# A change to a kernel

A Trainium2 kernel in raw Bass. Each change is traced through the code before it is run; then its result is given, and at the end why.

## The kernel

This version passes the check below.

~~~python
from contextlib import ExitStack
import concourse.bass as bass
from concourse import mybir
P = 128
ALU = mybir.AluOpType
ACT = mybir.ActivationFunctionType
F32 = mybir.dt.float32
F32R = mybir.dt.float32r
F16 = mybir.dt.float16
I32 = mybir.dt.int32
def dlrm_tower(nc, x, ids, tables, w_top1, b_top1, w_top2, b_top2, w_top3, out):
    batch, dim = x.shape
    n_tables = len(tables)
    feats = n_tables + 1
    hidden1, hidden2 = w_top2.shape
    pairs = feats * (feats - 1) // 2
    assert dim == P and feats <= 32 and w_top1.shape[0] == 2 * dim + pairs
    HALVES = 2
    UNITS = 2
    TILES = HALVES * UNITS
    UNIT = HALVES * P
    BLOCK = TILES * P
    BLOCKS = batch // BLOCK
    LANES = 4
    SLOT = P // LANES
    GCOLS = feats - 1
    QUADS = P // LANES
    FILL = 4
    GR_BANKS = QUADS // FILL
    COL_BANKS = -(-GCOLS // FILL)
    PAIR_CHUNKS = 3
    PCH = pairs // PAIR_CHUNKS
    assert PCH * PAIR_CHUNKS == pairs and PCH <= P
    N1, N2 = hidden1 // P, hidden2 // P
    pair_at = [g * feats - g * (g + 1) // 2 for g in range(GCOLS)]
    HOT = 6
    hot = sorted(sorted(range(n_tables), key=lambda f: (tables[f].shape[0], -f))[:HOT])
    cold = [f for f in range(n_tables) if f not in hot]
    DUOS = HOT // 2
    VOCAB = tables[hot[0]].shape[0]
    CHUNKS = -(-VOCAB // P)
    VP = VOCAB // CHUNKS
    assert VP * CHUNKS == VOCAB and VOCAB <= 2048 and all(tables[f].shape[0] == VOCAB for f in hot)
    in_rows = [0] + [f + 1 for f in cold]
    ROW_BANKS = -(-len(in_rows) // FILL)
    TP = DUOS + HALVES * ROW_BANKS
    ROWS_AT = (2 * DUOS, 2 * DUOS + ROW_BANKS)
    IDS_AT = DUOS - TP
    GR = HALVES * GR_BANKS
    gathers = [[k for k in range(FILL * b, min(FILL * b + FILL, len(in_rows))) if k > 0] for b in range(ROW_BANKS)]
    GATHERED = [16 * len(group) for group in gathers]
    PT = COL_BANKS + PAIR_CHUNKS
    MM = N1 + N2 + 1
    RING = 4
    AHEAD = RING - 1
    STEPS = DUOS * CHUNKS
    assert HOT % 2 == 0 and UNITS * TP % 2 == 0 and GR % 2 == 0 and STEPS % RING == 0 and AHEAD < CHUNKS
    GROWS = (LANES - 1) * SLOT + feats - 1
    def plan(first, last, u):
        steps = []
        def some(of, n=1):
            for _ in range(min(n, len(of))):
                steps.append(of.pop(0))
        gram0, gram1 = ([("gram", h, k) for k in range(GR_BANKS)] for h in range(HALVES))
        rows0, rows1 = ([("rows", h, k) for k in range(ROW_BANKS)] for h in range(HALVES))
        columns = [("columns", k, 0) for k in range(COL_BANKS)]
        packed_pairs = [("pairs", c, 0) for c in range(PAIR_CHUNKS)]
        if last:
            with_x = [("open1", n, 0) for n in range(N1)]
            with_pairs = [("more1", n, c) for c in range(PAIR_CHUNKS) for n in range(N1)]
            some(rows1)
            some(gram0, 2)
            some(rows1)
            steps.append(("commit", 0, 0))
            while rows1:
                some(gram0, 3)
                some(with_x)
                some(rows1)
            some(gram1, GR_BANKS)
            some(columns, COL_BANKS)
            some(packed_pairs, PAIR_CHUNKS)
            some(with_pairs, len(with_pairs))
            assert not (gram0 or with_x)
            return steps + [("wide2", c, 0) for c in range(N1)] + [("wide3", 0, 0)]
        hots = [("hot", d, c) for d in range(DUOS) for c in range(CHUNKS)]
        ids_ = [("ids", d, 0) for d in range(DUOS)]
        mlp = [("layer1", n, 0) for n in range(N1)] + [("layer2", n, 0) for n in range(N2)]
        mlp += [("weigh3", 0, 0), ("layer3", 0, 0)]
        if first or u == 0:
            mlp = packed_pairs = []
        if first or u == 1:
            columns = []
        if first and u == 0:
            gram0 = gram1 = rows1 = []
        steps.append(("lead", 0, 0))
        for s in range(GR_BANKS):
            some(packed_pairs)
            some(hots, -(-(len(hots) - ROW_BANKS) // (GR_BANKS - s)))
            some(gram0)
            if s % 2 == 1 and not packed_pairs:
                some(mlp)
        for s in range(ROW_BANKS):
            some(rows1)
            some(hots)
            if s == ROW_BANKS // 2:
                some(mlp)
        some(ids_)
        for s in range(GR_BANKS):
            some(gram1)
            if s == 0 and u == 0 and not first:
                steps.append(("commit", 0, 0))
            some(ids_)
            if s % 2 == 1:
                some(mlp)
            if u == 1 and not first and s >= 2:
                some(rows0)
        if first and u == 1:
            steps.append(("split_w1", 0, 0))
        while columns:
            some(rows0)
            some(columns)
        some(rows0, len(rows0))
        assert not (hots or mlp or packed_pairs or ids_ or gram0 or gram1 or rows1)
        return steps
    def runs(features):
        found, at = [], 0
        while at < len(features):
            n = 1
            while at + n < len(features) and features[at + n] - features[at + n - 1] == features[at + min(1, n)] - features[at]:
                n += 1
            found.append((at, features[at], features[at + 1] - features[at] if n > 1 else 1, n))
            at += n
        return found
    with ExitStack() as ctx:
        def sb(name, shape, dt=F32):
            return ctx.enter_context(nc.sbuf_tensor(name, shape, dt))
        def banks(name):
            return [ctx.enter_context(nc.psum_tensor(f"{name}{s}", [P, 512], F32)) for s in range(2)]
        def sem(name):
            return ctx.enter_context(nc.semaphore(name))
        index_both = sb("index", [P, HALVES, n_tables], I32)
        index = [index_both[:, s, :] for s in range(HALVES)]
        hot_all = sb("hot_all", [P, batch // P + 2 * HALVES, HOT], F16)
        hot_ids = [sb(f"hot_ids{s}", [P, HALVES, HOT], F16) for s in range(UNITS)]
        ids_cols = sb("ids_cols", [P, DUOS, 2 * UNIT], F16)
        onehot = sb("onehot", [P, RING, 2 * UNIT], F32R)
        high = sb("high", [P, HOT, CHUNKS, P], F32R)
        low = sb("low", [P, HOT, CHUNKS, P], F32R)
        rows = [sb(f"rows{s}", [P, len(in_rows), P]) for s in range(HALVES)]
        feat = sb("feat", [P, TILES, P, SLOT])
        x_high = sb("x_high", [P, BLOCK], F32R)
        x_low = sb("x_low", [P, BLOCK], F32R)
        gram = sb("gram", [P, GCOLS, P])
        packed = sb("packed", [P, LANES, pairs])
        pair_high = sb("pair_high", [P, PAIR_CHUNKS, BLOCK], F32R)
        pair_low = sb("pair_low", [P, PAIR_CHUNKS, BLOCK], F32R)
        h1 = sb("h1", [P, N1, BLOCK])
        h2 = packed[:].rearrange("q j p -> q (j p)")[:, 0:N2 * BLOCK].rearrange("p (c b) -> p c b", c=N2)
        w1x_high = sb("w1x_high", [P, hidden1], F32R)
        w1x_low = sb("w1x_low", [P, hidden1], F32R)
        w1p_high = sb("w1p_high", [P, PAIR_CHUNKS, hidden1], F32R)
        w1p_low = sb("w1p_low", [P, PAIR_CHUNKS, hidden1], F32R)
        w2 = sb("w2", [P, N1, hidden2])
        y = h1[0:1, 0, :]
        small = sb("small", [P, N2 + N1 + N2 + CHUNKS])
        w3, b1, b2 = small[:, 0:N2], small[:, N2:N2 + N1], small[:, N2 + N1:2 * N2 + N1]
        ones = feat[:, 0, 0, feats:feats + 1]
        row_of = small[:, 2 * N2 + N1:]
        ident = sb("ident", [P, P])
        ident16 = sb("ident16", [P, P], F16)
        raw = [h1[:, 2 * s:2 * s + 2, :].rearrange("p n b -> p (n b)").rearrange("p (c d) -> p c d", d=P)
               for s in range(2)]
        w1p = h1[:, 0:PAIR_CHUNKS, 0:hidden1]
        spare = packed[:].rearrange("q j p -> q (j p)")
        all_index = spare[:, 0:batch // P * n_tables].bitcast(I32).rearrange("p (t f) -> p t f", f=n_tables)
        row_of_int = spare[:, batch // P * n_tables:batch // P * n_tables + CHUNKS].bitcast(I32)
        w1x, w1x_again = spare[:, 0:hidden1], spare[:, hidden1:2 * hidden1]
        tp = banks("tp")
        ht = banks("ht")
        gr = banks("gr")
        cm = banks("cm")
        wide = ht + cm
        weights_landed = sem("weights_landed")
        raw_landed = [sem(f"raw_landed{s}") for s in range(2)]
        high_ready = sem("high_ready")
        low_ready = sem("low_ready")
        w1x_summed = sem("w1x_summed")
        w1_ready = sem("w1_ready")
        ident16_ready = sem("ident16_ready")
        ident_zeroed = sem("ident_zeroed")
        ident_ready = sem("ident_ready")
        row_of_made = sem("row_of_made")
        row_of_ready = sem("row_of_ready")
        feat_padded = sem("feat_padded")
        index_landed = [sem(f"index_landed{s}") for s in range(HALVES)]
        all_index_landed = sem("all_index_landed")
        hot_all_ready = sem("hot_all_ready")
        pair_high_ready = sem("pair_high_ready")
        w1_landed = sem("w1_landed")
        w1_high_ready = sem("w1_high_ready")
        x_high_ready = sem("x_high_ready")
        x_landed = [sem(f"x_landed{s}") for s in range(HALVES)]
        rows_landed = [[sem(f"rows_landed{s}_{k}") for k in range(ROW_BANKS)] for s in range(HALVES)]
        hot_ids_ready = sem("hot_ids_ready")
        tp_full = sem("tp_full")
        tp_taken = sem("tp_taken")
        onehot_ready = sem("onehot_ready")
        onehot_used = sem("onehot_used")
        ht_taken = sem("ht_taken")
        gr_full = sem("gr_full")
        gr0_taken = sem("gr0_taken")
        gr1_taken = sem("gr1_taken")
        pt_full = sem("pt_full")
        pt_taken = sem("pt_taken")
        weighed = sem("weighed")
        mm_full = sem("mm_full")
        mm_taken = sem("mm_taken")
        tile_begun = sem("tile_begun")
        x_committed = sem("x_committed")
        y_stored = sem("y_stored")
        WEIGHTS = 16 * 4
        W1 = 16 * 3
        block = ctx.enter_context(nc.Block())
        def peeled(eng, body):
            body(0)
            with eng.Fori(1, BLOCKS) as i:
                body(i)
            body(BLOCKS)
        def pt(i):
            return tp + gr if isinstance(i, int) and i == BLOCKS - 1 else cm
        def first(i):
            return isinstance(i, int) and i == 0
        def last(i):
            return isinstance(i, int) and i == BLOCKS
        @block.sync
        def _(sp):
            def load_unit(i, u):
                n = UNITS * i + u
                start = i * BLOCK + u * UNIT
                for h in range(HALVES):
                    if not (first(i) and u == 0):
                        sp.wait_ge(tp_full, TP * (n - 1) + ROWS_AT[h] + ROW_BANKS)
                    sp.dma_start(index[h], ids[bass.ds(start + h * P, P), :]).then_inc(index_landed[h], 16)
                    sp.dma_start(rows[h][:, 0, :], x[bass.ds(start + h * P, P), :]).then_inc(x_landed[h], 16)
            def load_raw(t):
                s = t % 2
                if t >= 2:
                    sp.wait_ge(low_ready, t - 1)
                sp.dma_start(raw[s][0:VP], tables[hot[t]].rearrange("(p c) d -> p c d", c=CHUNKS)) \
                    .then_inc(raw_landed[s], 16)
            def load_w1():
                sp.wait_ge(low_ready, HOT)
                sp.dma_start(w1p[0:PCH], w_top1[P:P + pairs, :].rearrange("(c p) n -> p c n", p=PCH)) \
                    .then_inc(w1_landed, 16)
                sp.wait_ge(hot_all_ready, 1)
                sp.dma_start(w1x, w_top1[0:P, :]).then_inc(w1_landed, 16)
                sp.dma_start(w1x_again, w_top1[P + pairs:2 * P + pairs, :]).then_inc(w1_landed, 16)
            def load_weights():
                sp.dma_start(w2[:], w_top2.rearrange("(c p) n -> p c n", p=P)).then_inc(weights_landed, 16)
                with nc.allow_non_contiguous_dma(reason="a few hundred words, once"):
                    sp.dma_start(w3, w_top3.rearrange("(c p) o -> p (c o)", p=P)).then_inc(weights_landed, 16)
                    sp.dma_start(b1, b_top1.rearrange("(c p) -> p c", p=P)).then_inc(weights_landed, 16)
                    sp.dma_start(b2, b_top2.rearrange("(c p) -> p c", p=P)).then_inc(weights_landed, 16)
            def body(i):
                if last(i):
                    return
                for u in range(UNITS):
                    load_unit(i, u)
                    if first(i) and u == 0:
                        for t in range(HOT):
                            load_raw(t)
                            if t == 1:
                                load_weights()
                        load_w1()
            peeled(sp, body)
        @block.gpsimd
        def _(pool):
            def constants():
                nc.gpsimd.memset(ident[:], 0.0).then_inc(ident_zeroed, 1)
                pool.wait_ge(ident_zeroed, 1)
                nc.gpsimd.affine_select(out=ident[:], in_=ident[:], compare_op=ALU.not_equal, fill=1.0, base=0,
                                        pattern=[[-1, P]], channel_multiplier=1).then_inc(ident_ready, 1)
                nc.gpsimd.iota(row_of_int, pattern=[[1, CHUNKS]], base=0, channel_multiplier=CHUNKS) \
                    .then_inc(row_of_made, 1)
            def body(i):
                if first(i):
                    constants()
                if last(i):
                    return
                for u in range(UNITS):
                    n = UNITS * i + u
                    for h in range(HALVES):
                        pool.wait_ge(index_landed[h], 16 * (n + 1))
                        if not (first(i) and u == 0):
                            pool.wait_ge(tp_full, TP * (n - 1) + ROWS_AT[h] + ROW_BANKS)
                        pool.sem_inc(tile_begun, 1)
                        for landed, group in zip(rows_landed[h], gathers):
                            for k in group:
                                f = cold[k - 1]
                                nc.gpsimd.indirect_dma_start(
                                    rows[h][:, k, :], None, tables[f][:, :],
                                    bass.IndirectOffsetOnAxis(ap=index[h][:, f:f + 1], axis=0)) \
                                    .then_inc(landed, 16)
            peeled(pool, body)
        @block.tensor
        def _(pe):
            def tp_bank(i, u, k):
                if not (first(i) and TP * u + k < 2):
                    pe.wait_ge(tp_taken, TP * (UNITS * i + u) + k - 1)
                return tp[(TP * u + k) % 2]
            def spread_ids(i, u, k, d):
                to = tp_bank(i, u, k)
                for e in range(2):
                    for h in range(HALVES):
                        at = (e * HALVES + h) * P
                        t = 2 * d + e
                        ins = nc.tensor.matmul(to[:, at:at + P], hot_ids[(u + (k >= DUOS)) % UNITS][:, h, t:t + 1].to_broadcast([P, P]),
                                               ident16[:], start=True, stop=True)
                ins.then_inc(tp_full, 1)
            def turn_rows(i, u, h, k):
                n = UNITS * i + u
                if k == 0:
                    pe.wait_ge(x_landed[h], 16 * (n + 1))
                pe.wait_ge(rows_landed[h][k], GATHERED[k] * (n + 1))
                to = tp_bank(i, u, ROWS_AT[h] + k)
                for r in range(FILL * k, min(FILL * k + FILL, len(in_rows))):
                    at = (r - FILL * k) * P
                    ins = nc.tensor.transpose(to[:, at:at + P], rows[h][:, r, :], ident[:])
                ins.then_inc(tp_full, 1)
            def look_up(i, u, d, c):
                n = UNITS * i + u
                if c == 0 and not (first(i) and u == 0 and d < 2):
                    pe.wait_ge(ht_taken, DUOS * n + d - 1)
                if c == 0 and first(i) and u == 0:
                    pe.wait_ge(low_ready, 2 * d + 2)
                pe.wait_ge(onehot_ready, STEPS * n + CHUNKS * d + c + 1)
                for e in range(2):
                    t = 2 * d + e
                    to = ht[(DUOS * u + d) % 2][:, e * UNIT:(e + 1) * UNIT]
                    moving = onehot[0:VP, (CHUNKS * d + c) % RING, e * UNIT:(e + 1) * UNIT]
                    nc.tensor.matmul(to, high[0:VP, t, c, :], moving, start=(c == 0 and e == 0), stop=False,
                                     skip_group_check=True)
                    ins = nc.tensor.matmul(to, low[0:VP, t, c, :], moving, start=False, stop=(c == CHUNKS - 1),
                                           skip_group_check=True)
                ins.then_inc(onehot_used, 1)
            def gram_bank(i, u, h, k):
                n = UNITS * i + u
                if k == 0:
                    pe.wait_ge(tp_taken, TP * n + ROWS_AT[h] + ROW_BANKS)
                    if h == 0:
                        pe.wait_ge(ht_taken, DUOS * (n + 1))
                m = GR * n + GR_BANKS * h + k
                if not (first(i) and u == 0 and h == 0 and k < 2):
                    pe.wait_ge((gr0_taken, gr1_taken)[k % 2], GR // 2 * n + (GR_BANKS * h + k) // 2)
                for q in range(FILL):
                    b = LANES * (FILL * k + q)
                    items = feat[:, HALVES * u + h, b:b + LANES, :]
                    ins = nc.tensor.matmul(gr[k % 2][0:GROWS, q * LANES * GCOLS:(q + 1) * LANES * GCOLS],
                                           items.rearrange("d j f -> d (j f)")[:, 1:1 + GROWS],
                                           items[:, :, 0:GCOLS], start=True, stop=True)
                ins.then_inc(gr_full, 1)
            def turn_columns(i, k):
                if k == 0:
                    pe.wait_ge(gr0_taken, GR // 2 * UNITS * (i + 1))
                    pe.wait_ge(gr1_taken, GR // 2 * UNITS * (i + 1))
                if k >= len(pt(i)):
                    pe.wait_ge(pt_taken, PT * i + k + 1 - len(pt(i)))
                for g in range(FILL * k, min(FILL * k + FILL, GCOLS)):
                    at = (g - FILL * k) * P
                    ins = nc.tensor.transpose(pt(i)[k % len(pt(i))][:, at:at + GROWS], gram[0:GROWS, g, :],
                                              ident[0:GROWS, 0:GROWS])
                ins.then_inc(pt_full, 1)
            def turn_pairs(i, c):
                k = COL_BANKS + c
                if c == 0:
                    pe.wait_ge(pt_taken, PT * i + COL_BANKS)
                else:
                    pe.wait_ge(pt_taken, PT * i + k + 1 - len(pt(i)))
                for j in range(LANES):
                    ins = nc.tensor.transpose(pt(i)[k % len(pt(i))][0:PCH, j * P:(j + 1) * P],
                                              packed[:, j, c * PCH:(c + 1) * PCH], ident[:])
                ins.then_inc(pt_full, 1)
            def mm_bank(i, k):
                if k == 0:
                    pe.wait_ge(pt_taken, PT * (i + 1) - 1)
                elif k >= 2:
                    pe.wait_ge(mm_taken, MM * i + k - 1)
                return cm[(PT + k) % 2]
            def layer1(i, n):
                to = mm_bank(i, n)
                if n == 0:
                    pe.wait_ge(x_committed, i + 1)
                    pe.wait_ge(w1_ready, 2)
                    pe.wait_ge(weights_landed, WEIGHTS)
                cols = slice(n * P, (n + 1) * P)
                parts = [(w1x_high[:, cols], w1x_low[:, cols], x_high[:], x_low[:])]
                parts += [(w1p_high[0:PCH, c, cols], w1p_low[0:PCH, c, cols], pair_high[0:PCH, c, :],
                           pair_low[0:PCH, c, :]) for c in range(PAIR_CHUNKS)]
                for c, (w_high, w_low, high_, low_) in enumerate(parts):
                    if n == 0 and c == 1:
                        pe.wait_ge(pt_taken, PT * (i + 1))
                    nc.tensor.matmul(to[:], w_high, high_, start=(c == 0), stop=False)
                    nc.tensor.matmul(to[:], w_high, low_, start=False, stop=False)
                    ins = nc.tensor.matmul(to[:], w_low, high_, start=False, stop=(c == PAIR_CHUNKS))
                ins.then_inc(mm_full, 1)
            def layer1_part(i, n, part):
                if n == 0:
                    if part == 0:
                        pe.wait_ge(x_committed, i + 1)
                        pe.wait_ge(mm_taken, MM * i)
                        pe.wait_ge(ht_taken, DUOS * UNITS * (i + 1))
                    else:
                        pe.wait_ge(pt_taken, PT * i + COL_BANKS + part)
                to, cols = wide[n], slice(n * P, (n + 1) * P)
                if part == 0:
                    w_high, w_low, high_, low_ = w1x_high[:, cols], w1x_low[:, cols], x_high[:], x_low[:]
                else:
                    w_high, w_low = w1p_high[0:PCH, part - 1, cols], w1p_low[0:PCH, part - 1, cols]
                    high_, low_ = pair_high[0:PCH, part - 1, :], pair_low[0:PCH, part - 1, :]
                nc.tensor.matmul(to[:], w_high, high_, start=(part == 0), stop=False)
                nc.tensor.matmul(to[:], w_high, low_, start=False, stop=False)
                ins = nc.tensor.matmul(to[:], w_low, high_, start=False, stop=(part == PAIR_CHUNKS))
                if part == PAIR_CHUNKS:
                    ins.then_inc(mm_full, 1)
            def layer2_wide(i, c):
                pe.wait_ge(mm_taken, MM * i + c + 1)
                for n in range(N2):
                    ins = nc.tensor.matmul(gr[n][:], w2[:, c, n * P:(n + 1) * P], h1[:, c, :],
                                           start=(c == 0), stop=(c == N1 - 1))
                    if c == N1 - 1:
                        ins.then_inc(mm_full, 1)
            def layer2(i, n):
                to = mm_bank(i, N1 + n)
                if n == 0:
                    pe.wait_ge(mm_taken, MM * i + N1)
                for c in range(N1):
                    ins = nc.tensor.matmul(to[:], w2[:, c, n * P:(n + 1) * P], h1[:, c, :],
                                           start=(c == 0), stop=(c == N1 - 1))
                ins.then_inc(mm_full, 1)
            def layer3(i):
                to = mm_bank(i, N1 + N2)
                pe.wait_ge(weighed, N2 * (i + 1))
                nc.tensor.matmul(to[0:1, :], ones, h2[:, 0, :], start=True, stop=True).then_inc(mm_full, 1)
            def layer3_wide(i):
                to = mm_bank(i, N1 + N2)
                for c in range(N2):
                    pe.wait_ge(mm_taken, MM * i + N1 + c + 1)
                    ins = nc.tensor.matmul(to[0:1, :], w3[:, c:c + 1], h2[:, c, :], start=(c == 0), stop=(c == N2 - 1))
                ins.then_inc(mm_full, 1)
            def body(i):
                if first(i):
                    pe.wait_ge(ident_ready, 1)
                    pe.wait_ge(ident16_ready, 1)
                    pe.wait_ge(feat_padded, 1)
                    pe.wait_ge(hot_ids_ready, 1)
                    for d in range(DUOS):
                        spread_ids(0, 0, d, d)
                for u in range(1 if last(i) else UNITS):
                    for what, a, b in plan(first(i), last(i), u):
                        if what == "ids":
                            if a == 0:
                                pe.wait_ge(hot_ids_ready, UNITS * i + u + 2)
                            spread_ids(i, u, DUOS + a, a)
                        elif what == "rows":
                            if a == 0:
                                turn_rows(i, u, a, b)
                            else:
                                turn_rows(i - (u == 0), (u + 1) % UNITS, a, b)
                        elif what == "hot":
                            look_up(i, u, a, b)
                        elif what == "gram":
                            gram_bank(i - (u == 0), (u + 1) % UNITS, a, b)
                        elif what == "columns":
                            turn_columns(i - 1, a)
                        elif what == "pairs":
                            turn_pairs(i - 1, a)
                        elif what == "layer1":
                            layer1(i - 1, a)
                        elif what == "open1":
                            layer1_part(i - 1, a, 0)
                        elif what == "more1":
                            layer1_part(i - 1, a, b + 1)
                        elif what == "layer2":
                            layer2(i - 1, a)
                        elif what == "wide2":
                            layer2_wide(i - 1, a)
                        elif what == "layer3":
                            layer3(i - 1)
                        elif what == "wide3":
                            layer3_wide(i - 1)
            peeled(pe, body)
        @block.scalar
        def _(act):
            def pick_ids(n, u):
                nc.scalar.copy(hot_ids[u][:], hot_all[:, bass.ds(HALVES * n, HALVES), :]).then_inc(hot_ids_ready, 1)
            def take_high(d):
                for t in (2 * d, 2 * d + 1):
                    act.wait_ge(raw_landed[t % 2], 16 * (t // 2 + 1))
                    nc.scalar.copy(high[0:VP, t], raw[t % 2][0:VP]).then_inc(high_ready, 1)
            def take_ids(i, u, k, d):
                n = UNITS * i + u
                act.wait_ge(tp_full, TP * n + k + 1)
                if d == 0 and k >= DUOS:
                    act.wait_ge(onehot_ready, STEPS * (n + 1))
                nc.scalar.copy(ids_cols[:, d, :], tp[(TP * u + k) % 2][:]).then_inc(tp_taken, 1)
            def take_rows(i, u, h, k):
                n = UNITS * i + u
                m = ROWS_AT[h] + k
                t = HALVES * u + h
                features = in_rows[FILL * k:FILL * k + FILL]
                act.wait_ge(tp_full, TP * n + m + 1)
                src = tp[(TP * u + m) % 2]
                if k == 0:
                    if t == 0 and not first(i):
                        act.wait_ge(x_committed, i)
                    if h == 0 and not first(i):
                        act.wait_ge(gr_full, GR * (n - 1))
                for at, f, step, count in runs(features):
                    to = feat[:, t, :, f:f + step * (count - 1) + 1:step]
                    ins = nc.scalar.copy(to.rearrange("d b f -> d f b"),
                                         src[:, at * P:(at + count) * P].rearrange("d (f b) -> d f b", b=P))
                ins.then_inc(tp_taken, 1)
            def take_looked_up(i, u, d):
                n = UNITS * i + u
                act.wait_ge(onehot_used, STEPS * n + CHUNKS * (d + 1))
                if d == 0 and not first(i):
                    act.wait_ge(gr_full, GR * (n - 1))
                a, b = hot[2 * d] + 1, hot[2 * d + 1] + 1
                for h in range(HALVES):
                    ins = nc.scalar.copy(feat[:, HALVES * u + h, :, a:b + 1:b - a].rearrange("d b e -> d e b"),
                                         ht[(DUOS * u + d) % 2][:].rearrange("d (e h b) -> d e h b", e=2, h=HALVES)
                                         [:, :, h, :])
                ins.then_inc(ht_taken, 1)
            def take_gram(i, u, h, k):
                act.wait_ge(gr_full, GR * (UNITS * i + u) + GR_BANKS * h + k + 1)
                quad = (HALVES * u + h) * QUADS + FILL * k
                for j in range(LANES):
                    part = slice(j * SLOT, j * SLOT + feats - 1)
                    src = gr[k % 2][part, 0:FILL * LANES * GCOLS].rearrange("p (q j g) -> p q j g", q=FILL, j=LANES)
                    ins = nc.scalar.copy(gram[part, :, quad:quad + FILL].rearrange("p g q -> p q g"), src[:, :, j, :])
                ins.then_inc(gr1_taken, 1)
            def take_pairs_high(i, c):
                k = COL_BANKS + c
                act.wait_ge(pt_full, PT * i + k + 1)
                nc.scalar.copy(pair_high[0:PCH, c, :], pt(i)[k % len(pt(i))][0:PCH, :]).then_inc(pair_high_ready, 1)
            def split_w1_high():
                act.wait_ge(w1_landed, W1)
                nc.scalar.copy(w1p_high[0:PCH], w1p[0:PCH]).then_inc(w1_high_ready, 1)
                act.wait_ge(w1x_summed, 1)
                nc.scalar.copy(w1x_high[:], w1x).then_inc(w1_high_ready, 1)
            def relu(i, k, to, bias, bank=None):
                act.wait_ge(mm_full, MM * i + k + 1)
                nc.scalar.activation(to, (bank or cm[(PT + k) % 2])[:], ACT.Relu, bias=bias).then_inc(mm_taken, 1)
            def give_y(i):
                act.wait_ge(mm_full, MM * (i + 1))
                nc.scalar.copy(y.rearrange("o (q j) -> o j q", j=LANES),
                               cm[(PT + N1 + N2) % 2][0:1, :].rearrange("o (j q) -> o j q", j=LANES)).then_inc(mm_taken, 1)
                act.wait_ge(mm_taken, MM * (i + 1))
                act.dma_start(out[bass.ds(i * BLOCK, BLOCK), :].rearrange("b o -> o b"), y).then_inc(y_stored, 16)
            def body(i):
                if first(i):
                    act.dma_start(all_index, ids.rearrange("(t p) f -> p t f", p=P)).then_inc(all_index_landed, 16)
                    act.wait_ge(hot_all_ready, 1)
                    for u in range(UNITS):
                        pick_ids(u, u)
                    take_high(0)
                    for d in range(DUOS):
                        take_ids(0, 0, d, d)
                for u in range(1 if last(i) else UNITS):
                    for what, a, b in plan(first(i), last(i), u):
                        if what == "ids":
                            take_ids(i, u, DUOS + a, a)
                            if a == DUOS - 1:
                                pick_ids(UNITS * i + u + 2, u)
                        elif what == "rows":
                            if a == 0:
                                take_rows(i, u, a, b)
                            else:
                                take_rows(i - (u == 0), (u + 1) % UNITS, a, b)
                        elif what == "hot" and b == 0 and first(i) and u == 0 and a + 1 < DUOS:
                            take_high(a + 1)
                        elif what == "hot" and b == CHUNKS - 1:
                            take_looked_up(i, u, a)
                        elif what == "gram" and b % 2 == 1:
                            take_gram(i - (u == 0), (u + 1) % UNITS, a, b)
                        elif what == "split_w1":
                            split_w1_high()
                        elif what == "pairs":
                            take_pairs_high(i - 1, a)
                        elif what == "layer1":
                            relu(i - 1, a, h1[:, a, :], b1[:, a:a + 1])
                        elif what == "more1" and b == PAIR_CHUNKS - 1:
                            relu(i - 1, a, h1[:, a, :], b1[:, a:a + 1], wide[a])
                        elif what == "wide2" and a == N1 - 1:
                            for n in range(N2):
                                relu(i - 1, N1 + n, h2[:, n, :], b2[:, n:n + 1], gr[n])
                        elif what == "layer2":
                            relu(i - 1, N1 + a, h2[:, a, :], b2[:, a:a + 1])
                        elif what in ("layer3", "wide3"):
                            give_y(i - 1)
                    if (u == UNITS - 1 or last(i)) and not first(i):
                        act.wait_ge(y_stored, 16 * i)
            peeled(act, body)
        @block.vector
        def _(dve):
            def take_low(d):
                for t in (2 * d, 2 * d + 1):
                    dve.wait_ge(high_ready, t + 1)
                    nc.vector.tensor_tensor(low[0:VP, t], raw[t % 2][0:VP], high[0:VP, t].bitcast(F32),
                                            ALU.subtract).then_inc(low_ready, 1)
            def split_w1():
                dve.wait_ge(w1_landed, W1)
                nc.vector.tensor_tensor(w1x, w1x, w1x_again, ALU.add).then_inc(w1x_summed, 1)
                dve.wait_ge(w1_high_ready, 1)
                nc.vector.tensor_tensor(w1p_low[0:PCH], w1p[0:PCH], w1p_high[0:PCH].bitcast(F32),
                                        ALU.subtract).then_inc(w1_ready, 1)
                dve.wait_ge(w1_high_ready, 2)
                nc.vector.tensor_tensor(w1x_low[:], w1x, w1x_high[:].bitcast(F32), ALU.subtract).then_inc(w1_ready, 1)
            def make_onehot(i, u, m):
                n = UNITS * i + u
                d, c = divmod(m, CHUNKS)
                if c == 0:
                    if first(i) and u == 0:
                        dve.wait_ge(tp_taken, d + 1)
                    else:
                        dve.wait_ge(tp_taken, TP * n + IDS_AT + d + 1)
                if not (first(i) and u == 0 and m < RING):
                    dve.wait_ge(onehot_used, STEPS * n + m - RING + 1)
                nc.vector.tensor_scalar(onehot[0:VP, m % RING, :], ids_cols[0:VP, d, :], row_of[0:VP, c:c + 1], None,
                                        ALU.is_equal).then_inc(onehot_ready, 1)
            def take_gram(i, u, h, k):
                dve.wait_ge(gr_full, GR * (UNITS * i + u) + GR_BANKS * h + k + 1)
                quad = (HALVES * u + h) * QUADS + FILL * k
                for j in range(LANES):
                    part = slice(j * SLOT, j * SLOT + feats - 1)
                    src = gr[k % 2][part, 0:FILL * LANES * GCOLS].rearrange("p (q j g) -> p q j g", q=FILL, j=LANES)
                    ins = nc.vector.tensor_copy(gram[part, :, quad:quad + FILL].rearrange("p g q -> p q g"),
                                                src[:, :, j, :])
                ins.then_inc(gr0_taken, 1)
            def commit_x(i):
                dve.wait_ge(tp_taken, TP * (UNITS * i - 1) + ROWS_AT[1] + 1)
                block_x = feat[:, :, :, 0].rearrange("d t (q j) -> d t q j", j=LANES)
                high_, low_ = (part[:].rearrange("d (j t q) -> d t q j", j=LANES, t=TILES) for part in (x_high, x_low))
                nc.vector.tensor_copy(high_, block_x).then_inc(x_high_ready, 1)
                dve.wait_ge(x_high_ready, i)
                nc.vector.tensor_tensor(low_, block_x, high_.bitcast(F32), ALU.subtract).then_inc(x_committed, 1)
            def take_columns(i, k):
                dve.wait_ge(pt_full, PT * i + k + 1)
                for g in range(FILL * k, min(FILL * k + FILL, GCOLS)):
                    at = (g - FILL * k) * P
                    src = pt(i)[k % len(pt(i))][:, at:at + P].rearrange("q (j f) -> q j f", j=LANES)
                    ins = nc.vector.tensor_copy(packed[:, :, pair_at[g]:pair_at[g] + feats - 1 - g],
                                                src[:, :, g:feats - 1])
                ins.then_inc(pt_taken, 1)
            def take_pairs(i, c):
                k = COL_BANKS + c
                dve.wait_ge(pt_full, PT * i + k + 1)
                dve.wait_ge(pair_high_ready, PAIR_CHUNKS * i + c + 1)
                nc.vector.tensor_tensor(pair_low[0:PCH, c, :], pt(i)[k % len(pt(i))][0:PCH, :], pair_high[0:PCH, c, :].bitcast(F32),
                                        ALU.subtract).then_inc(pt_taken, 1)
            def weigh3(i):
                dve.wait_ge(mm_taken, MM * i + N1 + 1)
                nc.vector.tensor_scalar(h2[:, 0, :], h2[:, 0, :], w3[:, 0:1], None, ALU.mult).then_inc(weighed, 1)
                dve.wait_ge(weighed, N2 * i + 1)
                dve.wait_ge(mm_taken, MM * i + N1 + 2)
                nc.vector.scalar_tensor_tensor(h2[:, 0, :], h2[:, 1, :], w3[:, 1:2], h2[:, 0, :], ALU.mult, ALU.add) \
                    .then_inc(weighed, 1)
            def body(i):
                if first(i):
                    nc.vector.memset(feat[:, :, :, feats:SLOT], 1.0).then_inc(feat_padded, 1)
                    dve.wait_ge(row_of_made, 1)
                    nc.vector.tensor_copy(row_of, row_of_int).then_inc(row_of_ready, 1)
                    dve.wait_ge(row_of_ready, 1)
                    dve.wait_ge(ident_ready, 1)
                    nc.vector.tensor_copy(ident16[:], ident[:]).then_inc(ident16_ready, 1)
                    nc.vector.memset(hot_all[:, batch // P:, :], 0.0)
                    dve.wait_ge(all_index_landed, 16)
                    for at, f, step, count in runs(hot):
                        ins = nc.vector.tensor_copy(hot_all[:, 0:batch // P, at:at + count],
                                                    all_index[:, :, f:f + step * (count - 1) + 1:step])
                    ins.then_inc(hot_all_ready, 1)
                    take_low(0)
                for u in range(1 if last(i) else UNITS):
                    for what, a, b in plan(first(i), last(i), u):
                        if what == "lead" and not last(i):
                            for m in range(AHEAD):
                                make_onehot(i, u, m)
                        elif what == "hot":
                            m = CHUNKS * a + b
                            if first(i) and u == 0 and b == CHUNKS // 2 and a + 1 < DUOS:
                                take_low(a + 1)
                            if m + AHEAD < STEPS:
                                make_onehot(i, u, m + AHEAD)
                        elif what == "gram" and b % 2 == 0:
                            take_gram(i - (u == 0), (u + 1) % UNITS, a, b)
                        elif what == "columns":
                            take_columns(i - 1, a)
                        elif what == "pairs":
                            take_pairs(i - 1, a)
                        elif what == "commit":
                            commit_x(i)
                        elif what == "weigh3":
                            weigh3(i - 1)
                        elif what == "split_w1":
                            split_w1()
            peeled(dve, body)
def kernel(**inputs):
    import numpy as _np
    import concourse.bacc as _bacc
    from concourse import mybir as _mybir
    from concourse.bass_utils import run_bass_kernel_spmd as _run
    nc = _bacc.Bacc("TRN2", target_bir_lowering=False, num_devices=1)
    arrays, dram = {}, {}
    for name, value in inputs.items():
        a = _np.ascontiguousarray(value)
        arrays[f"in_{name}"] = a
        dram[name] = nc.dram_tensor(f"in_{name}", a.shape, _mybir.dt.from_np(a.dtype), kind="ExternalInput").ap()
    tables = [dram[f"tbl_{n}"] for n in range(dram["ids"].shape[1])]
    batch = dram["ids"].shape[0]
    out = nc.dram_tensor("out_y", (batch, 1), _mybir.dt.float32, kind="ExternalOutput").ap()
    dlrm_tower(nc, dram["r_dense_features"], dram["ids"], tables, dram["W_top1"], dram["b_top1"],
               dram["W_top2"], dram["b_top2"], dram["W_top3"], out)
    r = _run(nc, [arrays], core_ids=[0])
    return r.results[0]["out_y"]
~~~

## The check

Each version is built for the chip and then run in the instruction-level simulator with its race detector on. The run must end, and the outputs must be finite and agree with the reference within bounds. A version can fail by a data race, a semaphore race, a deadlock, NaN or inf, wrong values, a read of memory that it has not written, or a refusal by the build. The simulator fills memory that was never written with NaN and refuses most reads of bytes that still belong to an earlier tile.

## Change 1, to the kernel above

~~~diff
--- before.py
+++ after.py
@@ -76,6 +76,8 @@
                 some(gram0, 3)
                 some(with_x)
                 some(rows1)
+            some(gram1, 1)
+            steps.append(("split_w2", 0, 0))
             some(gram1, GR_BANKS)
             some(columns, COL_BANKS)
             some(packed_pairs, PAIR_CHUNKS)
@@ -179,6 +181,10 @@
         ht = banks("ht")
         gr = banks("gr")
         cm = banks("cm")
+        over_high, over_low = (part[:].rearrange("p t c d -> p (t c d)") for part in (high, low))
+        w2_high, w2_low = (part[:, 0:N1 * hidden2].rearrange("p (c n) -> p c n", c=N1) for part in (over_high, over_low))
+        h1_high, h1_low = (part[:, N1 * hidden2:N1 * (hidden2 + BLOCK)].rearrange("p (c b) -> p c b", c=N1)
+                           for part in (over_high, over_low))
         wide = ht + cm
         weights_landed = sem("weights_landed")
         raw_landed = [sem(f"raw_landed{s}") for s in range(2)]
@@ -212,6 +218,10 @@
         gr1_taken = sem("gr1_taken")
         pt_full = sem("pt_full")
         pt_taken = sem("pt_taken")
+        w2_high_ready = sem("w2_high_ready")
+        w2_ready = sem("w2_ready")
+        h1_made = sem("h1_made")
+        h1_ready = sem("h1_ready")
         weighed = sem("weighed")
         mm_full = sem("mm_full")
         mm_taken = sem("mm_taken")
@@ -228,6 +238,8 @@
             body(BLOCKS)
         def pt(i):
             return tp + gr if isinstance(i, int) and i == BLOCKS - 1 else cm
+        def gram_banks(i, h):
+            return gr + tp if isinstance(i, int) and i == BLOCKS - 1 and h == 1 else gr
         def first(i):
             return isinstance(i, int) and i == 0
         def last(i):
@@ -349,13 +361,15 @@
                     pe.wait_ge(tp_taken, TP * n + ROWS_AT[h] + ROW_BANKS)
                     if h == 0:
                         pe.wait_ge(ht_taken, DUOS * (n + 1))
-                m = GR * n + GR_BANKS * h + k
+                ring = gram_banks(i, h)
+                to = ring[k % len(ring)]
+                more = len(ring) - 2
                 if not (first(i) and u == 0 and h == 0 and k < 2):
-                    pe.wait_ge((gr0_taken, gr1_taken)[k % 2], GR // 2 * n + (GR_BANKS * h + k) // 2)
+                    pe.wait_ge((gr0_taken, gr1_taken)[k % 2], GR // 2 * n + (GR_BANKS * h + k - min(more, k // 2 * 2)) // 2)
                 for q in range(FILL):
                     b = LANES * (FILL * k + q)
                     items = feat[:, HALVES * u + h, b:b + LANES, :]
-                    ins = nc.tensor.matmul(gr[k % 2][0:GROWS, q * LANES * GCOLS:(q + 1) * LANES * GCOLS],
+                    ins = nc.tensor.matmul(to[0:GROWS, q * LANES * GCOLS:(q + 1) * LANES * GCOLS],
                                            items.rearrange("d j f -> d (j f)")[:, 1:1 + GROWS],
                                            items[:, :, 0:GCOLS], start=True, stop=True)
                 ins.then_inc(gr_full, 1)
@@ -423,10 +437,14 @@
                 if part == PAIR_CHUNKS:
                     ins.then_inc(mm_full, 1)
             def layer2_wide(i, c):
-                pe.wait_ge(mm_taken, MM * i + c + 1)
+                pe.wait_ge(w2_ready, 1)
+                pe.wait_ge(h1_ready, c + 1)
                 for n in range(N2):
-                    ins = nc.tensor.matmul(gr[n][:], w2[:, c, n * P:(n + 1) * P], h1[:, c, :],
-                                           start=(c == 0), stop=(c == N1 - 1))
+                    cols = slice(n * P, (n + 1) * P)
+                    nc.tensor.matmul(gr[n][:], w2_high[:, c, cols], h1_high[:, c, :], start=(c == 0), stop=False)
+                    nc.tensor.matmul(gr[n][:], w2_high[:, c, cols], h1_low[:, c, :], start=False, stop=False)
+                    ins = nc.tensor.matmul(gr[n][:], w2_low[:, c, cols], h1_high[:, c, :],
+                                           start=False, stop=(c == N1 - 1))
                     if c == N1 - 1:
                         ins.then_inc(mm_full, 1)
             def layer2(i, n):
@@ -536,7 +554,7 @@
                 quad = (HALVES * u + h) * QUADS + FILL * k
                 for j in range(LANES):
                     part = slice(j * SLOT, j * SLOT + feats - 1)
-                    src = gr[k % 2][part, 0:FILL * LANES * GCOLS].rearrange("p (q j g) -> p q j g", q=FILL, j=LANES)
+                    src = gram_banks(i, h)[k % len(gram_banks(i, h))][part, 0:FILL * LANES * GCOLS].rearrange("p (q j g) -> p q j g", q=FILL, j=LANES)
                     ins = nc.scalar.copy(gram[part, :, quad:quad + FILL].rearrange("p g q -> p q g"), src[:, :, j, :])
                 ins.then_inc(gr1_taken, 1)
             def take_pairs_high(i, c):
@@ -590,7 +608,11 @@
                         elif what == "layer1":
                             relu(i - 1, a, h1[:, a, :], b1[:, a:a + 1])
                         elif what == "more1" and b == PAIR_CHUNKS - 1:
-                            relu(i - 1, a, h1[:, a, :], b1[:, a:a + 1], wide[a])
+                            relu(i - 1, a, h1_high[:, a, :], b1[:, a:a + 1], wide[a])
+                        elif what == "split_w2":
+                            act.wait_ge(onehot_used, STEPS * UNITS * BLOCKS)
+                            act.wait_ge(weights_landed, WEIGHTS)
+                            nc.scalar.copy(w2_high, w2[:]).then_inc(w2_high_ready, 1)
                         elif what == "wide2" and a == N1 - 1:
                             for n in range(N2):
                                 relu(i - 1, N1 + n, h2[:, n, :], b2[:, n:n + 1], gr[n])
@@ -633,7 +655,7 @@
                 quad = (HALVES * u + h) * QUADS + FILL * k
                 for j in range(LANES):
                     part = slice(j * SLOT, j * SLOT + feats - 1)
-                    src = gr[k % 2][part, 0:FILL * LANES * GCOLS].rearrange("p (q j g) -> p q j g", q=FILL, j=LANES)
+                    src = gram_banks(i, h)[k % len(gram_banks(i, h))][part, 0:FILL * LANES * GCOLS].rearrange("p (q j g) -> p q j g", q=FILL, j=LANES)
                     ins = nc.vector.tensor_copy(gram[part, :, quad:quad + FILL].rearrange("p g q -> p q g"),
                                                 src[:, :, j, :])
                 ins.then_inc(gr0_taken, 1)
@@ -658,6 +680,13 @@
                 dve.wait_ge(pair_high_ready, PAIR_CHUNKS * i + c + 1)
                 nc.vector.tensor_tensor(pair_low[0:PCH, c, :], pt(i)[k % len(pt(i))][0:PCH, :], pair_high[0:PCH, c, :].bitcast(F32),
                                         ALU.subtract).then_inc(pt_taken, 1)
+            def split_h1(i, n):
+                dve.wait_ge(mm_full, MM * i + n + 1)
+                nc.vector.tensor_scalar(h1[:, n, :], wide[n][:], b1[:, n:n + 1], 0.0, ALU.add, ALU.max).then_inc(h1_made, 1)
+                dve.wait_ge(h1_made, n + 1)
+                dve.wait_ge(mm_taken, MM * i + n + 1)
+                nc.vector.tensor_tensor(h1_low[:, n, :], h1[:, n, :], h1_high[:, n, :].bitcast(F32),
+                                        ALU.subtract).then_inc(h1_ready, 1)
             def weigh3(i):
                 dve.wait_ge(mm_taken, MM * i + N1 + 1)
                 nc.vector.tensor_scalar(h2[:, 0, :], h2[:, 0, :], w3[:, 0:1], None, ALU.mult).then_inc(weighed, 1)
@@ -701,6 +730,11 @@
                             commit_x(i)
                         elif what == "weigh3":
                             weigh3(i - 1)
+                        elif what == "split_w2":
+                            dve.wait_ge(w2_high_ready, 1)
+                            nc.vector.tensor_tensor(w2_low, w2[:], w2_high.bitcast(F32), ALU.subtract).then_inc(w2_ready, 1)
+                        elif what == "more1" and b == PAIR_CHUNKS - 1:
+                            split_h1(i - 1, a)
                         elif what == "split_w1":
                             split_w1()
             peeled(dve, body)
~~~

### Trace

1. Hunks in order.
 - `plan`, last branch: one `gram1` step, then `("split_w2",0,0)`, then the remaining `gram1` steps.
 - Views `w2_high/low` and `h1_high/low` laid over `high` and `low`.
 - Semaphores `w2_high_ready`, `w2_ready`, `h1_made`, `h1_ready`.
 - `gram_banks`: `gr + tp` for the last block, h=1.
 - `gram_bank`: the ring and its wait value.
 - `layer2_wide`: three F32R products per (c,n), with new waits.
 - Both `take_gram` bodies: source bank.
 - ACT: the final `relu` writes `h1_high`, plus a `split_w2` copy.
 - DVE: `split_h1` and the `split_w2` subtract.

2. Sizes. The printed code fixes BLOCK=512, QUADS=32, GR_BANKS=8 and GR=16. `wide` holds four banks and `raw` needs h1 chunks 0..3, so N1=4. `gr[n]` and the h2 use suggest N2=2 and hidden2=256. With 26 tables: GCOLS=26, COL_BANKS=7, PT=10, MM=7, ROW_BANKS=6, TP=15. The table count is inferred, since `setup_inputs` is not shown. The raw view of 1024 words gives CHUNKS=8, so `high` has 6*8*128=6144 words per partition.

3. Do the overlays fit? `w2_high` takes words 0..1023 and `h1_high` takes 1024..3071. Both are below 6144 and start word-aligned. SBUF does not grow.

4. Is the old content of `high`/`low` dead? PE reads both in `look_up`, which increments `onehot_used`. ACT waits for `STEPS*UNITS*BLOCKS`, the total of every lookup, before writing `w2_high`. DVE writes `w2_low` after `w2_high_ready`, so it follows the same wait. `h1_high` is written later on ACT, and `h1_low` after `mm_full` from PE matmuls issued behind all lookups. No reader of table data remains.

5. Who writes `w2_high` before PE reads it? `nc.scalar.copy(w2_high, w2[:])` follows `act.wait_ge(weights_landed, WEIGHTS)`. DVE subtracts and increments `w2_ready`, and PE waits for 1. All 128 partitions are written, so rows VP..127 of the overlay are not stale. The outputs are F32R tiles, as in `take_high` and `take_low`, and `.bitcast(F32)` is used on the subtract input in the same way as before. This is legal for both engines.

6. The gram ring, i=BLOCKS-1. Only body(BLOCKS) passes this as an int, with unit 1; the loop's i is not an int, so units there use `gr`. Wait values relative to 8n:
 - k=0: (8+0-0)//2=4, the evens of h=0. Right.
 - k=1: 9//2=4, the odds of h=0. Right.
 - k=2,3: bank tp0/tp1, value 4.
 - k=4: (12-2)//2=5, so k=0 was taken from gr0. Right.
 - k=5: 11//2=5. Right.
 - k=6: 12//2=6, so k=2 was taken from tp0. Right.
 - k=7: 13//2=6. Right.
 Elsewhere `more`=0 and the old value results.

7. Are the tp banks empty at k=2? At h=1,k=0 PE waits `tp_taken >= TP*n + ROWS_AT[1]+ROW_BANKS` = 15n+18. Total takes are 3+15(n+1)=15n+18, so every turn has been evacuated. The `while rows1` loop empties `rows1` before `gram1`. Afterwards `turn_columns` k=0 waits for all of `gr0_taken` and `gr1_taken`, which covers gram data in tp too.

8. Do the consumers choose the same bank? Both call `gram_banks(i, h)[k % len(...)]` with the same i and h; even k goes to DVE, odd k to ACT. Partitions j*32..j*32+25 lie within GROWS=122, which PE wrote. They agree.

9. Can `split_w2` stall the ring? ACT waits only for lookups and weights, both earlier. DVE waits for that ACT copy. PE may pause at k=5 for an ACT take behind the copy, but nothing in the copy depends on PE's later work. No cycle.

10. `layer2_wide` waits. `h1_ready >= c+1` comes after DVE's `mm_taken >= MM*i+c+1`, so the ACT write of `h1_high` is ordered too. The gr banks were last used for column/pair indices 6 and 7, and `more1` waited for `pt_taken` up to all ten. Per bank, start appears only on the first product of c=0 and stop on the last of c=3, and the two groups are in different banks. Accumulation holds.

11. h1 bytes. DVE now writes `h1[:,n,:]`, where `y` is row 0 of chunk 0. Could the previous output DMA still read it? ACT waits `y_stored >= 16*i` at the end of body(BLOCKS-1), then later produces `pair_high_ready`, which DVE waits for before the final split. Ordered. `give_y` writes after layer 3, which follows all `h1_ready`. The value is also sound: DVE's own relu minus the rounded `h1_high` absorbs small differences, and the same-engine read is guarded by `h1_made`.

12. What orders the two readers of `wide[n]`? ACT: `act.wait_ge(mm_full, MM * i + k + 1)`, then the activation reads `wide[a][:]`, all 128 partitions and 512 columns. DVE: `dve.wait_ge(mm_full, MM * i + n + 1)`, then `tensor_scalar(h1[:, n, :], wide[n][:], ...)`. For n=0 both waits are `mm_full >= 7i+1`, met by one PE increment. The line `dve.wait_ge(mm_taken, MM * i + n + 1)` stands after the DVE PSUM read, so it protects only the subtract. `h1_made` is waited on by DVE alone. Nothing separates the two reads in either direction.

13. Does read against read matter? The Trainium skill's PSUM page says two engines on the same bank and quadrant at once raise `PSUM_COLLISION`, reads against reads included, and that ScalarE-read with VectorE-read did so on 20/20 executes, with wrong data in the readers. Here the overlap covers a whole bank in all four quadrants, each stream hundreds of nanoseconds long and released by one event. By contrast `take_pairs` waits for `pair_high_ready` before DVE touches the bank that ACT read, and grams split banks by parity. The hazard repeats for n=1..3.

14. Could the bank reuse fail afterwards? `layer3_wide` writes cm[0], which is wide[2]; all four `h1_ready` increments precede it. Closed.

15. Weighing. The gram ring, overlays, counters and values hold up. The one unordered pair is ACT and DVE on `wide[n]`, a PSUM bank conflict released by the same `mm_full`. The remaining doubt is whether the race detector counts two reads of one bank; if it does not, the version should pass. The forecast is a bank conflict.

Verdict before the run: it fails with a data race (chance of passing: 42 in 100).

### Result

The version failed with a data race.

~~~text
PsumBankConflict: PSUM bank conflict (core 0): Activation READ(ht0) and the earlier DVE READ(ht0) both use PSUM bank 2, partitions 0-31, and nothing orders them: the earlier instruction is DVE instruction #596 and engine Activation is only synchronized with DVE instructions through #595.
Prior Instruction I-3723 : DVE TensorScalarPtr wait:S[mm_full]>=22 out=[dt.float32@h1_set:[[2048, 128], [1, 512]]] in=[dt.float32@ht0_set:[[512, 128], [1, 512]], dt.float32@small_set+2:[[16, 128], [1, 1]], 0] op0=AluOpType.add reverse0=False op1=AluOpType.max reverse1=False apply_transpose=False is_tensor_scalar_addr=False is_scalar_tensor_tensor=False is_tensor_tensor_scan=False negate_second_output=False  update:S[h1_made]++1
Current Instruction I-3009 : ACT Activation wait:S[mm_full]>=22 out=[dt.float32r@high_set+1024:[[6144, 128], [1, 512]]] in=[dt.float32@ht0_set:[[512, 128], [1, 512]], dt.float32@small_set+2:[[16, 128], [1, 1]], 1, 0] func=ActivationFunctionType.Relu  update:S[mm_taken]++1
~~~

## Trying a fix

Steps 12 and 13 found it: the message's bank 2 is `ht0`, which is `wide[0]`. I-3723 (DVE, #596) and I-3009 (Activation) both wait only for `mm_full` >= 22, which is 7*3+1. The `mm_taken` wait must precede the DVE read, for every n.

~~~diff
--- before.py
+++ after.py
@@ -682,8 +682,7 @@
                                         ALU.subtract).then_inc(pt_taken, 1)
             def split_h1(i, n):
-                dve.wait_ge(mm_full, MM * i + n + 1)
+                dve.wait_ge(mm_taken, MM * i + n + 1)
                 nc.vector.tensor_scalar(h1[:, n, :], wide[n][:], b1[:, n:n + 1], 0.0, ALU.add, ALU.max).then_inc(h1_made, 1)
                 dve.wait_ge(h1_made, n + 1)
-                dve.wait_ge(mm_taken, MM * i + n + 1)
                 nc.vector.tensor_tensor(h1_low[:, n, :], h1[:, n, :], h1_high[:, n, :].bitcast(F32),
                                         ALU.subtract).then_inc(h1_ready, 1)
~~~

ACT increments `mm_taken` when its read of `wide[n]` completes, so DVE now reads afterwards; ACT had waited for `mm_full`, so the matmuls are covered too. The same wait still precedes the subtract. ACT waits for nothing that DVE does in `split_h1` before its four activations, so no cycle arises. PE rewrites `wide[2]` only after all four `h1_ready` counts. A second fault hidden in the later `layer2_wide` part is the remaining risk, and a small one. Chance of passing: 92 in 100.

The patched version passed the check.

The run confirms that one moved `mm_taken` wait in `split_h1` clears the conflict for all four `wide` banks and that the check finds no other fault behind it; the patched version was not run on a chip. The patch cures the fault. The whole change stays, DVE's own `h1` included, and only the overlap of the two reads of one bank is given up, which was the fault itself.

## Why change 1 failed

The deciding rule, that a read by one engine and a read by another of one PSUM bank and quadrant conflict unless they are ordered, is in the Trainium skill's PSUM page and in the message. In the earlier kernel ACT was the sole reader of the layer 1 sums in `wide`, so its `mm_full` wait was enough there.

A chip can be harmed too if the two reads overlap: the page measured `PSUM_COLLISION` and wrong reader data for ScalarE-read with VectorE-read on one bank and quadrant.

The trace in hindsight. Steps 12 and 13 decided it, and they hold. The recounts agree, including the ring waits 4,4,4,4,5,5,6,6 of step 6 and the 15n+18 of step 7. The message confirms the row sizes 6144 for `high`, 2048 for `h1`, and the offset 1024 of `h1_high`. Step 2's table count was inferred from unshown inputs, though it fits `PCH * PAIR_CHUNKS == pairs` (351 = 3*117). The doubt left in step 15, whether the detector counts two reads of one bank, is settled: it does. The trace named no second fault, and the patched version passed with the gram ring and the overlays that the trace had cleared.

To carry over. When a change gives a second engine its own access, read or write, to a PSUM bank and quadrant that another engine already uses, check for a wait that orders the two accesses themselves. A wait placed after the second engine's PSUM access orders only what follows it.
